# A change to a kernel

A Trainium2 kernel in raw Bass. Each change is traced through the code before it is run; then its result is given, and at the end why.

## The inputs

From the reference program:

~~~python
kernel_name = 'mk_cond_resid_d4_seqx_r4_1e3813'
~~~

The reference program's inputs, by name, type and shape:

~~~text
x: float32 [16, 256, 256]
cond_1024: float32 [16, 256]
L0_cond_Wx: float32 [256, 256]
L0_cond_Wh: float32 [256, 256]
L0_cond_b: float32 [256]
L1_cond_Wx: float32 [256, 1024]
L1_cond_Wh: float32 [256, 1024]
L1_cond_b: float32 [1024]
L2_cond_gate_w: float32 [768, 4]
L2_cond_gate_b: float32 [4]
L2_cond_time_w: float32 [256, 8]
L2_cond_time_b: float32 [8]
L2_cond_ew1: float32 [4, 256, 1024]
L2_cond_eb1: float32 [4, 1024]
L2_cond_ew2: float32 [4, 1024, 256]
L2_cond_eb2: float32 [4, 256]
L2_cond_sw1: float32 [256, 1024]
L2_cond_sb1: float32 [1024]
L2_cond_sw2: float32 [1024, 256]
L2_cond_sb2: float32 [256]
L3_cond_base_up: float32 [256, 256]
L3_cond_base_down: float32 [256, 256]
L3_cond_ln_gamma: float32 [256]
L3_cond_ln_beta: float32 [256]
L3_cond_W1: float32 [256, 256]
L3_cond_bias1: float32 [256]
L3_cond_W2: float32 [256, 8192]
L3_cond_bias2: float32 [8192]
~~~

## The kernel

This version passes the check below. Parts that the changes do not touch are left out, as marked.

~~~python
from contextlib import ExitStack
import concourse.bass as bass
import numpy as np
from concourse import mybir
F32 = mybir.dt.float32
F16 = mybir.dt.float16
I32 = mybir.dt.int32
ALU = mybir.AluOpType
ACT = mybir.ActivationFunctionType
AX_X = mybir.AxisListType.X
P = 128
B, T, D = 16, 256, 256
C = D // P
U = 16
NB = T // U
G = 8
H = 4
E = 4
SHARED = E
F = 1024
M = F // P
R = 8
K3 = 3 * R
Q = 4
HI, LO = 0, 1
# ... lines 26 to 31 left out
HEAD, WRIST = T // 3, 2 * (T // 3)
# ... lines 33 to 35 left out
def build_program(nc, a, out, scratch):
    ctx = ExitStack()
    with ctx:
        def sb(name, shape, dt):
            return ctx.enter_context(nc.sbuf_tensor(name, shape, dt))
        def sem(name):
            return ctx.enter_context(nc.semaphore(name))
        X = sb("X", [P, C, B, T], F32)
# ... lines 44 to 50 left out
        stage = [sb(f"stage{i}", [P, 2048], F32) for i in range(2)]
# ... lines 52 to 62 left out
        XS = seq[:, 11264:12288].rearrange("p (g h c t b) -> p g h c t b", g=2, h=2, c=C, t=G)
# ... lines 64 to 70 left out
        ig = sb("ig", [P, C * B], F32)
        c2 = sb("c2", [P, C * B], F32)
        cell = sb("cell", [P, C * B], F32)
        tc = sb("tc", [P, C * B], F32)
        h2 = sb("h2", [P, C * B], F32)
        gel = sb("gel", [P, 2, 256], F32)
        GH = sb("GH", [P, 4, 2, 256], F16)
        blocksum = sb("blocksum", [P, C * B, NB], F32)
# ... lines 79 to 84 stand in the diff
        time_b = sb("time_b", [P, 2 * E], F32)
        sb1 = sb("sb1", [P, M], F32)
        sb2 = sb("sb2", [P, C], F32)
        eb1 = sb("eb1", [P, E, M], F32)
        eb2 = sb("eb2", [P, E, C], F32)
        condT = sb("condT", [P, C, B], F32)
        cond2 = sb("cond2", [P, C * B], F32)
        silu = sb("silu", [P, C * B], F32)
        tcond = sb("tcond", [P, C * B], F32)
        mod = sb("mod", [P, 2 * E, B], F32)
# ... lines 95 to 103 left out
        lowT = sb("lowT", [P, Q * C, B, R], F32)
        bias2 = sb("bias2", [P, Q * C, R], F32)
        bank = [ctx.enter_context(nc.psum_tensor(f"bank{i}", [P, 512], F32)) for i in range(8)]
        FIG, OB = bank[0:2], bank[2:4]
        RB, HB, YB = bank[4], bank[5:7], bank[7]
        low_bank = HB[0][:, 256:256 + P]
        mid_bank = [bank[0:2], bank[6:8]]
# ... lines 111 to 119 left out
        before = late(E, E, B)
# ... lines 121 to 130 left out
        w2_in = stage[1].rearrange("p (c n) -> p c n", c=C)
        rows = stage[1][:, 0:Q * D].bitcast(F16).rearrange("p (h k i d) -> p h k i d", h=2, k=2, i=4)
        dead = stage[0]
        down, up, upT = [dead[:, i * C * D:(i + 1) * C * D].rearrange("p (c n) -> p c n", c=C) for i in range(3)]
        low = [stage[1][0:K3, 512 * i:512 * (i + 1)].bitcast(F16) for i in range(2)]
# ... lines 136 to 143 left out
        names = """ld_stage0 ld_stage1 ld_small ld_first ld_cond ld_bias ld_rnn
            ld_x0 ld_x1 ld_x2 ld_x3 ld_x4 ld_x5 ld_x6 ld_x7
            ld_updown ld_low0 ld_low1 st_scratch st_out0 st_out1
            a_whi v_wlo g_const v_const pe_x a_x v_x
            pe_cond v_cond a_cond v_gate pe_gate a_gate v_xr v_x2p v_sum
            pe_rx pe_r a_rh  p_rlo p_x1 p_x1h p_x1l
            pe_fig pe_o a_fig a_o v_ig v_c2 a_tc v_hh v_h2 v_hl v_x2
            pe_h a_g v_gh v_gl pe_d pe_y v_y
            pe_mod v_seg v_oh v_wm v_idx v_ln a_ln v_route v_own p_b1 p_bias pe_w2 v_low pe_row a_row v_row
# ... lines 153 to 156 left out
        PIECE = 256
        N_RNN, N_LSTM, N_MATRIX = 1, 16, 8
        LSTM_SPLIT = N_RNN + N_LSTM
        SHARED_SPLIT = LSTM_SPLIT + 2 * N_MATRIX
        ALL_SPLIT = SHARED_SPLIT + 2 * E * N_MATRIX
        def rnn_piece():
            flat = lambda t: t.rearrange("p w c n -> p (w c n)")
            return flat(rnn_raw), S_RNN, flat(RW[:, HI]), flat(RW[:, LO])
        def lstm_piece(i):
            w, c, gate = i // 8, i // 4 % 2, i % 4
            scale = (S_LSTM, S_LSTM / 2)[w] * (2 if gate == 3 else 1)
            at = slice(gate * D, (gate + 1) * D)
            return (stage[w][:, (i % 8) * PIECE:(i % 8 + 1) * PIECE], scale, LW[:, HI, w, c, at], LW[:, LO, w, c, at])
        def shared_piece(i):
            w, at = i // N_MATRIX, slice(i % N_MATRIX * PIECE, (i % N_MATRIX + 1) * PIECE)
            j = 2 * SHARED + w
            return stage[w][:, at], (S_W1, S_W2)[w], WE[:, j, HI, at], WE[:, j, LO, at]
        def expert_piece(j, i):
# ... lines 175 to 181 stand in the diff
            return b * 8 + (16 - 8 * slot)
        cols = lambda name, k: a[name].rearrange("(m p) -> p m", p=P)
        def small_tables(engine):
            small = [(sb1[:, :], cols("L2_cond_sb1", M)), (sb2[:, :], cols("L2_cond_sb2", C)),
                     (gate_w[:, :, :], a["L2_cond_gate_w"].rearrange("(f p) e -> p f e", p=P)),
                     (time_w[:, :, :], a["L2_cond_time_w"].rearrange("(c p) e -> p c e", p=P)),
                     (gate_b[:, :], a["L2_cond_gate_b"].partition_broadcast(P)),
                     (time_b[:, :], a["L2_cond_time_b"].partition_broadcast(P)),
                     (bias2[:, :, :], a["L3_cond_bias2"].rearrange("(g p r) -> p g r", p=P, r=R)),
# ... lines 191 to 194 left out
            for dst, src in small:
                engine.dma_start(dst, src).then_inc(s["ld_small"], 16)
# ... lines 197 to 205 left out
        def _(sp):
            with nc.allow_non_contiguous_dma(reason="small tables, once"):
                sp.dma_start(cond[:, :], a["cond_1024"]).then_inc(s["ld_cond"], 16)
                wide = lambda w: w.rearrange("(c p) n -> p c n", p=P)
                def load_x(half, quarter):
                    some = slice(4 * quarter, 4 * quarter + 4)
                    sp.dma_start(xin[:, half, some, :], a["x"][some, half * P:(half + 1) * P, :].rearrange("b t d -> t b d")
                                 ).then_inc(s[f"ld_x{half * 4 + quarter}"], 16)
                for quarter in range(4):
                    load_x(0, quarter)
                for w, name in enumerate(("L0_cond_Wx", "L0_cond_Wh")):
                    sp.dma_start(rnn_raw[:, w], wide(a[name])).then_inc(s["ld_rnn"], 16)
                sp.wait_ge(s["g_const"], 3)
                for row in (0, 32):
                    sp.dma_start(bias_rows[row:row + 1, 0:4 * D],
                                 a["L1_cond_b"].rearrange("(a n) -> a n", a=1)).then_inc(s["ld_bias"], 16)
                    sp.dma_start(bias_rows[row:row + 1, 4 * D:5 * D],
                                 a["L0_cond_b"].rearrange("(a n) -> a n", a=1)).then_inc(s["ld_bias"], 16)
                for w, name in enumerate(("L1_cond_Wx", "L1_cond_Wh")):
                    sp.dma_start(stage[w][:, :].rearrange("p (c n) -> p c n", c=C), wide(a[name])
                                 ).then_inc(s[f"ld_stage{w}"], 16)
                for quarter in range(4):
                    load_x(1, quarter)
                small_tables(sp)
                sp.wait_ge(s["v_wlo"], N_RNN + N_LSTM // 2)
                sp.dma_start(stage[0][:, :].rearrange("p (c n) -> p c n", c=C), wide(a["L2_cond_sw1"])
                             ).then_inc(s["ld_stage0"], 16)
                sp.wait_ge(s["v_wlo"], LSTM_SPLIT)
# ... lines 234 to 249 stand in the diff
                sp.wait_ge(s["a_row"], 2)
                sp.wait_ge(s["v_row"], 2)
                for q in range(Q):
                    for place, h in enumerate((HI, LO, HI) if q in LEFT else (HI, HI, LO)):
                        row = rows[:, h, q // 2, q % 2 * 2:q % 2 * 2 + 2, :]
                        dst = scratch[place, :, q, :].rearrange("n (i d) -> n i d", i=2)
                        sp.dma_start(dst, row).then_inc(s["st_scratch"], 16)
                sp.wait_ge(s["st_scratch"], N_SCRATCH)
            def load_low(b, slot):
                sp.dma_start(low[slot], scratch[:, bass.ds(b * R, R), :, :].rearrange("h r q d -> h r (q d)")
                             ).then_inc(s[f"ld_low{slot}"], 16)
            def store_out(b, slot):
                sp.wait_ge(s["a_out"], b * 2 + 2)
                sp.dma_start(out[bass.ds(b, 1), :, :].rearrange("o (k p) d -> p (o k) d", p=P),
                             y4[:, slot]).then_inc(s[f"st_out{slot}"], 16)
            def step(b, slot, prev, this, next1, next2):
                if next2:
                    sp.wait_ge(s["pe_e1"], b + 1)
# ... lines 268 to 272 left out
            adapter_steps(sp, step)
            for slot in range(2):
                sp.wait_ge(s[f"st_out{slot}"], 16 * (B // 2))
        @block.gpsimd
        def _(pool):
# ... lines 278 to 285 left out
            def rnn_step(blk, r):
                n = blk * U + r
                slot = r % 2
                x = X[:, :, :, bass.ds(blk * U + r, 1)].rearrange("p c b o -> p (c b o)")
# ... lines 290 to 292 left out
                nc.gpsimd.tensor_tensor(RH[:, slot, LO], rf[:, slot], RH[:, slot, HI], ALU.subtract
                                        ).then_inc(s["p_rlo"], 1)
                nc.gpsimd.tensor_tensor(x1, x, h, ALU.add).then_inc(s["p_x1"], 1)
                xs = XS[:, (r // G) % 2]
                nc.gpsimd.tensor_tensor(xs[:, HI, :, r % G, :],
                                        X[:, :, :, bass.ds(blk * U + r, 1)].rearrange("p c b o -> p c (b o)"),
                                        rf[:, slot], ALU.add).then_inc(s["p_x1h"], 1)
                pool.wait_ge(s["p_x1"], 2 * n + 1)
                pool.wait_ge(s["p_x1h"], n + 1)
                nc.gpsimd.tensor_tensor(xs[:, LO, :, r % G, :], x1s[:, slot], xs[:, HI, :, r % G, :],
                                        ALU.subtract).then_inc(s["p_x1l"], 1)
# ... lines 304 to 307 left out
            with pool.Fori(0, NB - 1) as it:
# ... lines 309 to 313 left out
            for e in range(E):
                hot = oh[:, :, e].rearrange("p k (b o) -> p k b o", o=1).to_broadcast([P, 2, B, M])
                row = eb1[:, e].rearrange("p (k b m) -> p k b m", k=1, b=1).to_broadcast([P, 2, B, M])
                TT(tmp_bm if e else b1sel, hot, row, ALU.mult).then_inc(s["p_b1"], 1)
                steps += 1
                pool.wait_ge(s["p_b1"], steps)
                if e:
                    TT(b1sel, b1sel, tmp_bm, ALU.add).then_inc(s["p_b1"], 1)
# ... lines 322 to 326 left out
            for e in range(E):
                w = wmask[:, e].rearrange("p (o s) b -> p o (s b)", o=1).to_broadcast([P, C, 3 * B])
                row = eb2[:, e].rearrange("p (c o) -> p c o", o=1).to_broadcast([P, C, 3 * B])
                TT(tmp_y if e else flat, w, row, ALU.mult).then_inc(s["p_bias"], 1)
# ... lines 331 to 333 left out
                TT(flat, flat, more, ALU.add).then_inc(s["p_bias"], 1)
                steps += 1
                pool.wait_ge(s["p_bias"], steps)
            pool.wait_ge(s["v_y"], NB + 1)
            with pool.Fori(0, B) as b:
                for seg, (lo, hi_) in enumerate(SEGMENTS):
                    x = X[:, :, bass.ds(b, 1), lo:hi_].rearrange("p c o t -> p c (o t)")
                    y = ybias[:, :, seg, bass.ds(b, 1)].to_broadcast([P, C, hi_ - lo])
                    TT(x, x, y, ALU.add).then_inc(s["p_bias"], 1)
# ... lines 343 to 345 left out
            def x3_lo(b, slot):
                pool.wait_ge(s["a_x3"], b + 1)
                x = X[:, :, bass.ds(b, 1), :].rearrange("p c o t -> p c (o t)")
                TT(X3[:, slot, LO], x, X3[:, slot, HI], ALU.subtract).then_inc(s["p_x3"], 1)
# ... lines 350 to 352 left out
        def _(act):
            act.sem_inc(s["a_g"], M)
            with nc.allow_non_contiguous_dma(reason="small tables, once"):
                for dst, src in ((gamma[:, :], a["L3_cond_ln_gamma"].partition_broadcast(B)),
# ... lines 357 to 359 left out
                    act.dma_start(dst, src).then_inc(s["ld_first"], 16)
# ... lines 361 to 410 left out
            piece = 0
            for r in range(U):
                rnn_step(0, r)
                for _ in range(LSTM_PIECES[r]):
                    if piece % 8 == 0:
                        act.wait_ge(s[f"ld_stage{piece // 8}"], 16)
                    weight_hi(lstm_piece(piece))
                    piece += 1
            def block_steps(it, first, last, matrix=False):
                for u in range(U):
# ... lines 421 to 428 left out
                    if first:
                        if u % N_MATRIX == 0:
                            act.wait_ge(s[f"ld_stage{u // N_MATRIX}"], 32)
# ... lines 432 to 436 left out
                    if matrix and u in EXPERT_WINDOWS:
                        i = EXPERT_WINDOWS.index(u)
                        if i == 0:
                            act.wait_ge(s["ld_stage0"], it * 16 + 32)
# ... lines 441 to 451 left out
            for m in range(M):
                gelu(NB * M + m, m, 1 / S_W1, sb1[:, m:m + 1], HB)
                if m == 1:
                    act.wait_ge(s["v_gate"], 2)
# ... lines 456 to 502 left out
        def _(dve):
            dve.sem_inc(s["v_gh"], M)
            dve.sem_inc(s["v_gl"], M)
            dve.sem_inc(s["v_y"], 1)
            dve.sem_inc(s["v_x3"], 6)
            own = [0]
            def free(ins):
                own[0] += 1
                ins.then_inc(s["v_own"], 1)
            def link(ins):
                free(ins)
                dve.wait_ge(s["v_own"], own[0])
# ... lines 515 to 519 left out
            link(V.reduce_sum(st[:, 0:1], cond[:, :], AX_X))
            link(V.tensor_scalar(st[:, 1:2], st[:, 0:1], 1.0 / D, None, ALU.mult))
            link(V.tensor_scalar(ln[:, :], cond[:, :], st[:, 1:2], None, ALU.subtract))
            link(V.tensor_tensor(sq[:, :], ln[:, :], ln[:, :], ALU.mult))
            link(V.reduce_sum(st[:, 2:3], sq[:, :], AX_X))
            V.tensor_scalar(st[:, 3:4], st[:, 2:3], 1.0 / D, 1e-5, ALU.mult, ALU.add).then_inc(s["v_ln"], 1)
# ... lines 526 to 528 left out
            link(V.scalar_tensor_tensor(ln[:, :], ln[:, :], st[:, 0:1], gamma[:, :], ALU.mult, ALU.mult))
            V.tensor_tensor(ln[:, :], ln[:, :], beta[:, :], ALU.add).then_inc(s["v_ln"], 1)
            dve.wait_ge(s["pe_cond"], 1)
            V.tensor_copy(condT[:].rearrange("p c b -> p (c b)"), bank[4][:, 0:C * B]).then_inc(s["v_cond"], 1)
            dve.wait_ge(s["pe_cond"], 2)
            V.tensor_copy(lnT[:].rearrange("p c b -> p (c b)"), bank[4][:, C * B:2 * C * B]).then_inc(s["v_cond"], 1)
            dve.wait_ge(s["v_cond"], 2)
            flat = condT[:].rearrange("p c b -> p (c b)")
            lasth = lambda H, part: H[:, 1, part].rearrange("p c b -> p (c b)")
            link(V.tensor_scalar(cond2[:], flat, 2.0, None, ALU.mult))
            link(V.tensor_copy(lasth(RH, HI), flat))
            link(V.tensor_tensor(lasth(RH, LO), flat, lasth(RH, HI), ALU.subtract))
            link(V.tensor_copy(lasth(LH, HI), cond2[:]))
            V.tensor_tensor(lasth(LH, LO), cond2[:], lasth(LH, HI), ALU.subtract).then_inc(s["v_cond"], 1)
            dve.wait_ge(s["ld_bias"], 64)
            dve.wait_ge(s["v_const"], 3)
            for lo, hi_, scale in ((0, 3 * D, S_LSTM), (3 * D, 4 * D, 2 * S_LSTM), (4 * D, 5 * D, S_RNN)):
                link(V.tensor_scalar(bias_hi[:, lo:hi_], bias_rows[:, lo:hi_], scale, None, ALU.mult))
                link(V.tensor_copy(bias_pad[0:1, lo:hi_], bias_hi[0:1, lo:hi_]))
                link(V.scalar_tensor_tensor(bias_pad[32:33, lo:hi_], bias_rows[32:33, lo:hi_], scale,
                                            bias_hi[32:33, lo:hi_], ALU.mult, ALU.subtract))
            V.drain().then_inc(s["v_const"], 1)
            def weight_lo(n, piece):
                view, scale, hi, lo = piece
                dve.wait_ge(s["a_whi"], n + 1)
                V.scalar_tensor_tensor(lo, view, scale, hi, ALU.mult, ALU.subtract).then_inc(s["v_wlo"], 1)
            def x_out(half, i):
                dve.wait_ge(s["pe_x"], half * 8 + i + 1)
                V.tensor_copy(x_tiles(half, i), bank[i % 4][:, :].rearrange("p (b t) -> p b t", b=4)
# ... lines 558 to 561 left out
            xcb = X[:].rearrange("p c b t -> p (c b) t")
            xhl = XHL[:].rearrange("p h c b t -> p h (c b) t")
            def split_x(blk, piece):
                c, part_ = piece % C, piece // C
                src = X[:, c, :, bass.ds(blk * U, U)]
                dst = [XR[:, h, c].rearrange("p t b -> p b t") for h in (HI, LO)]
                if part_ == 0:
                    V.tensor_copy(dst[HI], src).then_inc(s["v_xr"], 1)
                else:
                    dve.wait_ge(s["v_xr"], blk * 4 + 2)
                    V.tensor_tensor(dst[LO], src, dst[HI], ALU.subtract).then_inc(s["v_xr"], 1)
            def split_x2(blk, piece):
                at = bass.ds(blk * U, U)
                if piece == 0:
                    dve.wait_ge(s["v_x2"], blk * U + U)
                    V.tensor_copy(xhl[:, HI, :, at], xcb[:, :, at]).then_inc(s["v_x2p"], 1)
                elif piece == 1:
                    dve.wait_ge(s["v_x2p"], blk * 2 + 1)
# ... lines 580 to 586 stand in the diff
                V.scalar_tensor_tensor(xcb[:, :, at], YB[:, :].rearrange("p (a t) -> p a t", t=U), 1 / S_W2,
                                       xcb[:, :, at], ALU.mult, ALU.add).then_inc(s["v_y"], 1)
            def split_g(tile, m):
                dve.wait_ge(s["a_g"], tile + 1)
                dve.wait_ge(s["pe_d"], tile - 3)
                V.tensor_copy(GH[:, m % 4, HI], gel[:, m % 2]).then_inc(s["v_gh"], 1)
                dve.wait_ge(s["v_gh"], tile + 1)
                V.tensor_tensor(GH[:, m % 4, LO], gel[:, m % 2], GH[:, m % 4, HI], ALU.subtract
                                ).then_inc(s["v_gl"], 1)
            def lstm_step(blk, u):
                n = blk * U + u
                slot = u % 2
                hh = LH[:, slot, HI].rearrange("p c b -> p (c b)")
                hl = LH[:, slot, LO].rearrange("p c b -> p (c b)")
                tf, ti, tg = [tfig[:, 2 * k:2 * k + 2, :].rearrange("p c b -> p (c b)") for k in range(3)]
                x = X[:, :, :, bass.ds(blk * U + u, 1)].rearrange("p c b o -> p (c b o)")
                dve.wait_ge(s["a_fig"], n + 1)
                V.scalar_tensor_tensor(fc[:], tf, 1.0, cell[:], ALU.add, ALU.mult)
                V.scalar_tensor_tensor(ig[:], ti, 1.0, tg, ALU.add, ALU.mult).then_inc(s["v_ig"], 1)
                dve.wait_ge(s["v_ig"], n + 1)
                V.tensor_tensor(c2[:], fc[:], ig[:], ALU.add).then_inc(s["v_c2"], 1)
                dve.wait_ge(s["v_c2"], n + 1)
                V.tensor_scalar(cell[:], c2[:], 0.5, None, ALU.mult)
                dve.wait_ge(s["a_tc"], n + 1)
                V.scalar_tensor_tensor(hh, to[:], 1.0, tc[:], ALU.add, ALU.mult).then_inc(s["v_hh"], 1)
                if not isinstance(n, int) or n > 0:
                    dve.wait_ge(s["v_x2"], n)
                V.scalar_tensor_tensor(h2[:], to[:], 1.0, tc[:], ALU.add, ALU.mult).then_inc(s["v_h2"], 1)
# ... lines 615 to 617 left out
                V.scalar_tensor_tensor(x, h2[:], 0.5, x, ALU.mult, ALU.add).then_inc(s["v_x2"], 1)
            dve.wait_ge(s["a_x"], 4)
            dve.wait_ge(s["v_x"], 4)
            for k in range(4):
                split_x(0, k)
            piece = 0
            for r in range(U):
                for _ in range(LSTM_PIECES[r]):
                    weight_lo(N_RNN + piece, lstm_piece(piece))
                    piece += 1
# ... lines 628 to 631 left out
                if r in (1, 2, 3, 4):
                    split_x(1, r - 1)
            cut = [HEAD // U, WRIST // U]
            spans = [(cut[0] * U, HEAD), (HEAD, cut[0] * U + U), (cut[1] * U, WRIST), (WRIST, cut[1] * U + U)]
            counts = [T, T - (WRIST - HEAD), T - HEAD]
            def cut_sums(h):
                if h == HI:
                    dve.wait_ge(s["v_x2p"], 2 * (NB - 1))
# ... lines 640 to 650 stand in the diff
                tail = segsum[:, 2:3, :].to_broadcast([P, 2, C * B])
                link(V.tensor_tensor(gate_in[:, 1:3], segsum[:, 0:2], tail, ALU.add))
                link(V.tensor_tensor(gate_in[:, 0], gate_in[:, 1], segsum[:, 1], ALU.add))
# ... lines 654 to 670 stand in the diff
                bias = bias2[:, bass.ds(g, 1), :].rearrange("p o (r k) -> p (o r) k", k=1).to_broadcast([P, R, B])
                V.tensor_tensor(lowT[:, bass.ds(g, 1)].rearrange("p o b r -> p (o r) b"), z, bias, ALU.add).then_inc(s["v_low"], 1)
            def row_lo(k):
                dve.wait_ge(s["a_row"], k + 1)
                flat = lambda h: rows[:, h, k].rearrange("p i d -> p (i d)")
                V.scalar_tensor_tensor(flat(LO), RB[:, :], S_LOW, flat(HI), ALU.mult, ALU.subtract
                                       ).then_inc(s["v_row"], 1)
            def block_steps(it, first, last, xr, matrix=False):
                for u in range(U):
                    lstm_step(it, u)
                    if last and u in ROW_WINDOWS:
                        row_lo(ROW_WINDOWS.index(u))
# ... lines 683 to 690 stand in the diff
                                split_g(it * M + m, m)
                    if first:
                        weight_lo(LSTM_SPLIT + u, shared_piece(u))
                    if matrix and u == ADD_WINDOW:
                        add_bias(it - 1)
# ... lines 696 to 707 stand in the diff
                block_steps(it, False, False, True, matrix=True)
            with dve.Fori(2 * E + 1, NB - 2) as it:
                block_steps(it, False, False, True)
# ... lines 711 to 725 stand in the diff
            gb = gate_b[:, :].rearrange("p (j o) -> p j o", o=1).to_broadcast([P, E, B])
            link(V.tensor_tensor(lg, zg[:, 0:E], gb, ALU.add))
            link(V.tensor_tensor(lg, lg, mod[:, 0:E], ALU.mult))
            link(V.tensor_tensor(lg, lg, mod[:, E:], ALU.add))
            link(V.reduce_max(g1, last_e(lg), AX_X))
            V.tensor_tensor(lg, lg, every(g1), ALU.subtract).then_inc(s["v_gate"], 1)
            tail_tile = iter(range(M))
            def split_next():
                m = next(tail_tile)
                split_g(NB * M + m, m)
# ... lines 736 to 738 left out
            link(V.reduce_sum(g1, last_e(pr), AX_X))
            link(V.reciprocal(g2, g1))
            link(V.tensor_tensor(pr, pr, every(g2), ALU.mult))
            ahead = pr.rearrange("p (j o) b -> p j o b", o=1).to_broadcast([P, E, E, B])
            ours = pr.rearrange("p (o e) b -> p o e b", o=1).to_broadcast([P, E, E, B])
            link(V.tensor_tensor(before, ahead, ours, ALU.is_gt))
            split_next()
            for e in range(1, E):
                free(V.tensor_tensor(before[:, 0:e, e], pr[:, 0:e], pr[:, e:e + 1].to_broadcast([P, e, B]), ALU.is_ge))
            dve.wait_ge(s["v_own"], own[0])
            link(V.reduce_sum(rank, before.rearrange("p j e b -> p e b j"), AX_X))
            for k in range(2):
                free(V.tensor_scalar(oh_s[:, k], rank, float(k), 1.0 / S_W2, ALU.is_equal, ALU.mult))
                free(V.tensor_scalar(oh[:, k], rank, float(k), None, ALU.is_equal))
            dve.wait_ge(s["v_own"], own[0])
            dve.sem_inc(s["v_oh"], 1)
            split_next()
            link(V.scalar_tensor_tensor(idx_f, oh[:, :, 2], 2.0, oh[:, :, 1], ALU.mult, ALU.add))
            link(V.scalar_tensor_tensor(idx_f, oh[:, :, 3], 3.0, idx_f, ALU.mult, ALU.add))
# ... lines 758 to 760 left out
            link(V.tensor_tensor(w_be, oh[:, 0], oh[:, 1], ALU.add))
            link(V.tensor_tensor(w_be, w_be, pr, ALU.mult))
            link(V.reduce_sum(g1, last_e(w_be), AX_X))
            link(V.tensor_scalar(g1, g1, 1e-8, None, ALU.add))
            split_next()
            link(V.reciprocal(g2, g1))
            link(V.tensor_tensor(w_be, w_be, every(g2), ALU.mult))
            by_seg = lambda t: t.rearrange("p e (o b) -> p e o b", o=1).to_broadcast([P, E, 3, B])
            link(V.tensor_copy(wmask, by_seg(w_be)))
            for e, seg in ((1, 1), (2, 0)):
                free(V.memset(wmask[:, e, seg], 0.0))
            dve.wait_ge(s["v_own"], own[0])
            dve.sem_inc(s["v_wm"], 1)
            split_next()
            for k in range(2):
                free(V.tensor_tensor(wprod[:, k], by_seg(oh_s[:, k]), wmask, ALU.mult))
            dve.wait_ge(s["v_own"], own[0])
            split_next()
            for k in range(2):
                free(V.reduce_sum(wslot[:, k], wprod[:, k].rearrange("p e s b -> p s b e"), AX_X))
            dve.wait_ge(s["v_own"], own[0])
            add_y(NB - 1)
            dve.wait_ge(s["pe_ad"], 1)
            V.tensor_scalar(upT[:].rearrange("p c n -> p (c n)"), bank[5][:, :], S_AD, None, ALU.mult
                            ).then_inc(s["v_ad"], 1)
            V.tensor_scalar(down, down, S_AD, None, ALU.mult).then_inc(s["v_ad"], 1)
            def routed_split(i, n):
                split_g((NB + 1) * M + i * (4 * M) + n, n)
            def routed_out(b, k, seg):
                lo, hi_ = SEGMENTS[seg]
                if seg == 0:
                    dve.wait_ge(s["pe_d"], (NB + 1) * M + b * (2 * M) + (k + 1) * M)
# ... lines 793 to 797 left out
                V.scalar_tensor_tensor(
                    x, [YB, bank[6]][k][:, :].rearrange("p (c t) -> p c t", c=C)[:, :, lo:hi_],
                    wslot[:, k, seg, bass.ds(b, 1)], x, ALU.mult, ALU.add).then_inc(s["v_x3"], 1)
# ... lines 801 to 814 left out
            def add_eff(n, b, slot, first):
# ... lines 816 to 818 left out
                V.tensor_tensor(weff_f[:, slot, n], bank[4 + n][:, :].rearrange("p (c n) -> p c n", c=C),
                                (down, upT)[n], ALU.add).then_inc(s[f"v_e{n}"], 1)
# ... lines 821 to 847 left out
        def _(pe):
            MM = nc.tensor.matmul
# ... lines 850 to 853 left out
            pe.sem_inc(s["pe_h"], M)
            pe.sem_inc(s["pe_d"], M)
# ... lines 856 to 873 left out
            def transpose_x(half, i):
                if i % C == 0:
                    pe.wait_ge(s[f"ld_x{half * 4 + i // C}"], 16)
# ... lines 877 to 889 left out
            def rnn_x(blk):
                pe.wait_ge(s["v_xr"], blk * 4 + 4)
# ... lines 892 to 917 left out
            def lstm_x(bank_, i, tile, group, steps):
                n = (steps.stop - steps.start) * B
                z = bank_[:, i * n:(i + 1) * n]
                MM(z, bias_pad[:, tile * P:(tile + 1) * P], ones_pad[:, 0:n], start=(i == 0), stop=False,
                   skip_group_check=True)
# ... lines 923 to 927 left out
            def o_x(g, i):
                lstm_x(OB[g], i, O_TILES[i], g, slice(0, G))
            def lstm_step(blk, u):
                n = blk * U + u
                old = (u + 1) % 2
                def tile_at(bank_, steps, i, tile):
                    at = i * steps * B + u % steps * B
# ... lines 935 to 939 left out
                for gates, done in ((fig, "pe_fig"), (o, "pe_o")):
                    for z, tile in gates:
                        for c in range(C):
                            for h in (HI, LO):
                                MM(z, LW[:, h, 1, c, tile * P:(tile + 1) * P], LH[:, old, HI, c],
                                   start=False, stop=False, skip_group_check=True)
                    if gates is fig and (not isinstance(n, int) or n > 0):
                        pe.wait_ge(s["v_hl"], n)
                    for z, tile in gates:
                        for c in range(C):
                            last = MM(z, LW[:, HI, 1, c, tile * P:(tile + 1) * P], LH[:, old, LO, c],
                                      start=False, stop=(c == C - 1), skip_group_check=True)
                    last.then_inc(s[done], 1)
            def hidden(tile, w, x, bank_, free):
                free()
# ... lines 955 to 957 left out
            def down_(tile, j, w, first, last_, ybank):
                pe.wait_ge(s["v_gl"], tile + 1)
                for c in range(C):
                    last = three(ybank[:, c * 256:(c + 1) * 256], lambda h: w(h, c),
                                 lambda h: GH[:, j % 4, h], first and c == 0, last_)
                last.then_inc(s["pe_d"], 1)
            def shared_hidden(blk, m):
                tile = blk * M + (M + m)
                def free():
                    if m == 0:
                        pe.wait_ge(s["v_x2p"], blk * 2 + 2)
                    pe.wait_ge(s["a_g"], tile - 1)
                hidden(tile, lambda h, c: SW1[:, h, c, m * P:(m + 1) * P],
                       lambda h, c: XHL[:, h, c, :, bass.ds(blk * U, U)], HB[m % 2], free)
            def shared_down(blk, m):
                if m == 0:
                    pe.wait_ge(s["v_y"], blk + 1)
                down_(blk * M + (M + m), m, lambda h, c: SW2[:, h, m, c * P:(c + 1) * P],
                      m == 0, m == M - 1, YB)
            def low_rank(g, r, tile):
                if r == 0:
                    pe.wait_ge(s["ld_stage1"], g * 16 + 48)
                pe.wait_ge(s["a_g"], tile + 1)
                for c in range(C):
                    last = MM(low_bank[:, r * B:(r + 1) * B], w2_in[:, c, r:8 * P:R], hidT[:, c, :],
                              start=(c == 0), stop=(c == C - 1), skip_group_check=True)
                if r == R - 1:
                    last.then_inc(s["pe_w2"], 1)
            def transpose_low(k):
# ... lines 987 to 989 left out
                else:
                    pe.wait_ge(s["v_row"], k)
# ... lines 992 to 995 left out
            pe.wait_ge(s["v_wlo"], N_RNN)
# ... lines 997 to 1002 left out
                if r in X_STEPS:
                    transpose_x(1, r - X_STEPS[0])
            pe.wait_ge(s["a_rh"], U)
            rnn_x(1)
            pe.wait_ge(s["p_x1l"], U)
            pe.wait_ge(s["v_wlo"], LSTM_SPLIT)
            pe.wait_ge(s["v_x"], 12)
            for i in range(6):
# ... lines 1011 to 1040 stand in the diff
                        pe.wait_ge(s["p_x1l"], it * U + U)
# ... lines 1042 to 1065 stand in the diff
            block_steps(0, True, False, True)
            pe.wait_ge(s["v_wlo"], SHARED_SPLIT)
            with pe.Fori(1, 2 * E + 1) as it:
                block_steps(it, False, False, True, matrix=True)
            with pe.Fori(2 * E + 1, NB - 2) as it:
                block_steps(it, False, False, True)
            block_steps(NB - 2, False, False, False)
            block_steps(NB - 1, False, True, False)
            for j in range(M + 2):
# ... lines 1075 to 1081 stand in the diff
            pe.wait_ge(s["a_g"], (NB + 1) * M)
            for l in range(C):
                for kk in range(C):
                    last = nc.tensor.transpose(bank[5][:, l * 256 + kk * P:l * 256 + (kk + 1) * P],
                                               up[:, kk, l * P:(l + 1) * P], idf[:])
            last.then_inc(s["pe_ad"], 1)
            pe.wait_ge(s["v_idx"], 1)
            pe.wait_ge(s["v_wlo"], ALL_SPLIT)
            we = WE[:].rearrange("p j h n -> p (j h n)")
            def expert_of(b, k):
                return pe.value_load(idx[0:1, k, bass.ds(b, 1)], min_val=0, max_val=E - 1)
            def routed_hidden(b, j, expert):
                m = j % M
                tile = (NB + 1) * M + b * (2 * M) + j
                hidden(tile, lambda h, c: we[:, bass.ds(expert * (4 * C * F) + ((h * C + c) * F + m * P), P)],
                       lambda h, c: XHL[:, h, c, bass.ds(b, 1), :].rearrange("p o t -> p (o t)"),
                       bank[j % 4], lambda: pe.wait_ge(s["a_g"], tile - 3))
            def routed_down(b, j, expert):
# ... lines 1100 to 1102 left out
                down_((NB + 1) * M + b * (2 * M) + j, j,
                      lambda h, c: we[:, bass.ds(expert * (4 * M * D) + (((2 + h) * M + m) * D + c * P), P)],
                      m == 0, m == M - 1, [YB, bank[6]][k])
            def routed_pair(i, last):
                batches = [i * 2, i * 2 + 1]
                experts = [[expert_of(b, k) for k in range(2)] for b in batches]
                if not last:
                    batches.append(i * 2 + 2)
                    experts.append([expert_of(i * 2 + 2, 0)])
# ... lines 1112 to 1116 left out
            first = expert_of(0, 0)
            for j in range(2):
                routed_hidden(0, j, first)
# ... lines 1120 to 1122 left out
            def matrix(n, b, slot, first):
# ... lines 1124 to 1126 left out
                if not first:
                    pe.wait_ge(s[f"v_e{n}"], b)
                for c in range(C):
                    last = MM(bank[4 + n][:, c * 256:(c + 1) * 256], low[slot][:, lq * D + c * P:lq * D + (c + 1) * P],
                              low[slot][:, rq * D:(rq + 1) * D], start=(c == 0), stop=True, skip_group_check=True)
                last.then_inc(s[f"pe_e{n}"], 1)
            def step(b, slot, prev, this, next1, next2):
                if prev:
                    if not isinstance(b, int) or b >= 2:
                        pe.wait_ge(s["a_out"], b * 2 - 2)
                    for tt in range(2):
                        for c in range(C):
                            for h in (HI, LO):
                                last = MM(bank[2 + tt][:, c * P:(c + 1) * P], X3[:, 1 - slot, h, c, tt * P:(tt + 1) * P],
                                          id64[:], start=(c == h == 0), stop=False, skip_group_check=True)
# ... lines 1142 to 1153 left out
                if prev:
                    pe.wait_ge(s["v_mid"], b * 2)
                    pe.wait_ge(s["v_w1"], b)
                    for tt in range(2):
                        for l in range(C):
                            last = three(bank[2 + tt][:, 0:256], lambda h: MH[:, 1 - slot, h, l, tt * P:(tt + 1) * P],
                                         lambda h: weff[:, 1 - slot, 1, h, l, :], False, l == C - 1)
                        last.then_inc(s["pe_out"], 1)
                if next1:
                    matrix(1, b + 1, 1 - slot, False)
                if next2:
                    matrix(0, b + 2, slot, False)
            matrix(0, 0, 0, True)
# ... lines 1167 to 1184 stand in the diff
LEFT = (1, 2)
GELU_TANH_SET = "gelu_apprx_tanh_and_others"
GELU_SET = "gelu_and_others"
def kernel(**inputs):
    import numpy as _np
    import concourse.bacc as _bacc
    from concourse.bass_utils import run_bass_kernel_spmd as _run
    nc = _bacc.Bacc("TRN2", target_bir_lowering=False, num_devices=1)
    arrays, aps = {}, {}
    for name, value in inputs.items():
        v = _np.ascontiguousarray(value)
        arrays[f"in_{name}"] = v
        aps[name] = nc.dram_tensor(f"in_{name}", v.shape, mybir.dt.from_np(v.dtype), kind="ExternalInput").ap()
    out = nc.dram_tensor("out", (B, T, D), F32, kind="ExternalOutput").ap()
    scratch = nc.dram_tensor("scratch", (3, B * R, Q, D), F16, kind="Internal").ap()
# ... lines 1200 to 1202 left out
~~~

## The check

Each version is built for the chip and then run in the instruction-level simulator with its race detector on. The run must end, and the outputs must be finite and agree with the reference within bounds. A version can fail by a data race, a semaphore race, a deadlock, NaN or inf, wrong values, a read of memory that it has not written, or a refusal by the build. The simulator fills memory that was never written with NaN and refuses most reads of bytes that still belong to an earlier tile.

## Change 1, to the kernel above

~~~diff
--- before.py
+++ after.py
@@ -79,6 +79,7 @@
         part = sb("part", [P, 2, 4, C * B], F32)
         segsum = sb("segsum", [P, 3, C * B], F32)
         gate_in = sb("gate_in", [P, 3, C * B], F32)
+        gate_last = sb("gate_last", [P, C, E], F32)
         gate_w = sb("gate_w", [P, 6, E], F32)
         time_w = sb("time_w", [P, C, 2 * E], F32)
         gate_b = sb("gate_b", [P, E], F32)
@@ -175,7 +176,7 @@
             at = slice(i * PIECE, (i + 1) * PIECE)
             part_ = lambda h: WE[:, bass.ds(j, 1), h, at].rearrange("p o n -> p (o n)")
             return stage[0][:, at], S_W1, part_(HI), part_(LO)
-        EXPERT_WINDOWS = (3, 5, 7, 9, 11, 13, 14, 15)
+        EXPERT_WINDOWS = (2, 4, 6, 8, 10, 12, 13, 14)
         def x_tiles(half, i):
             return X[:, i % C, 4 * (i // C):4 * (i // C) + 4, half * P:(half + 1) * P]
         def in_slot(b, slot):
@@ -234,16 +235,20 @@
                 sp.dma_start(stage[1][:, :].rearrange("p (m n) -> p m n", m=M), wide(a["L2_cond_sw2"])
                              ).then_inc(s["ld_stage1"], 16)
                 for j in range(2 * E):
-                    sp.wait_ge(s["v_wlo"], SHARED_SPLIT + j * N_MATRIX if j else LSTM_SPLIT + N_MATRIX)
-                    src = a[("L2_cond_ew1", "L2_cond_ew2")[j % 2]][j // 2]
-                    sp.dma_start(stage[0][:, :].rearrange("p (c n) -> p c n", c=(C, M)[j % 2]), wide(src)
-                                 ).then_inc(s["ld_stage0"], 16)
+                    def load_expert():
+                        sp.wait_ge(s["v_wlo"], SHARED_SPLIT + j * N_MATRIX if j else LSTM_SPLIT + N_MATRIX)
+                        src = a[("L2_cond_ew1", "L2_cond_ew2")[j % 2]][j // 2]
+                        sp.dma_start(stage[0][:, :].rearrange("p (c n) -> p c n", c=(C, M)[j % 2]), wide(src)
+                                     ).then_inc(s["ld_stage0"], 16)
                     if j == 0:
+                        load_expert()
                         sp.wait_ge(s["v_wlo"], SHARED_SPLIT)
                     else:
                         sp.wait_ge(s["pe_w2"], j)
                     sp.dma_start(w2_in, wide(a["L3_cond_W2"])[:, :, j * 1024:(j + 1) * 1024]
                                  ).then_inc(s["ld_stage1"], 16)
+                    if j > 0:
+                        load_expert()
                 sp.wait_ge(s["v_wlo"], ALL_SPLIT)
                 for dst, name in ((down, "L3_cond_base_down"), (up, "L3_cond_base_up")):
                     sp.dma_start(dst, wide(a[name])).then_inc(s["ld_updown"], 16)
@@ -580,7 +585,8 @@
                     V.tensor_tensor(xhl[:, LO, :, at], xcb[:, :, at], xhl[:, HI, :, at], ALU.subtract
                                     ).then_inc(s["v_x2p"], 1)
                 else:
-                    V.reduce_sum(blocksum[:, :, bass.ds(blk, 1)], xcb[:, :, at], AX_X).then_inc(s["v_sum"], 1)
+                    half = slice((piece - 2) * B, (piece - 1) * B)
+                    V.reduce_sum(blocksum[:, half, bass.ds(blk, 1)], xcb[:, half, at], AX_X).then_inc(s["v_sum"], 1)
             def add_y(blk):
                 dve.wait_ge(s["pe_d"], blk * M + 2 * M)
                 at = bass.ds(blk * U, U)
@@ -640,11 +646,12 @@
                 for k, (lo, hi_) in enumerate(spans):
                     free(V.reduce_sum(part[:, h, k, :], xhl[:, h, :, lo:hi_], AX_X))
             def seg_sums():
-                dve.wait_ge(s["v_sum"], NB - 1)
+                dve.wait_ge(s["v_sum"], 2 * (NB - 1))
                 for seg, (lo, hi_) in enumerate(((0, cut[0]), (cut[0] + 1, cut[1]), (cut[1] + 1, NB - 1))):
                     free(V.reduce_sum(segsum[:, seg, :], blocksum[:, :, lo:hi_], AX_X))
+            def seg_sums2():
+                dve.wait_ge(s["v_own"], own[0])
                 link(V.tensor_tensor(part[:, 0], part[:, 0], part[:, 1], ALU.add))
-            def seg_sums2():
                 link(V.tensor_tensor(segsum[:, 0:2], segsum[:, 0:2], part[:, 0, 0:2], ALU.add))
                 link(V.tensor_tensor(segsum[:, 1:3], segsum[:, 1:3], part[:, 0, 2:4], ALU.add))
             def means():
@@ -654,17 +661,25 @@
             def means2():
                 for k in range(3):
                     free(V.tensor_scalar(gate_in[:, k], gate_in[:, k], 1.0 / counts[k], None, ALU.mult))
+                dve.wait_ge(s["v_own"], own[0])
+                dve.sem_inc(s["v_gate"], 1)
+            def silu_cond():
                 dve.wait_ge(s["a_cond"], 3)
                 link(V.scalar_tensor_tensor(silu[:], tcond[:], 1.0, cond2[:], ALU.add, ALU.mult))
                 V.tensor_scalar(silu[:], silu[:], 0.25, None, ALU.mult).then_inc(s["v_seg"], 1)
+            def last_weights():
+                link(V.tensor_scalar(gate_last[:], gate_w[:, 0:C], 1.0 / counts[0], None, ALU.mult))
+                for k in (1, 2):
+                    link(V.scalar_tensor_tensor(gate_last[:], gate_w[:, C * k:C * k + C], 1.0 / counts[k], gate_last[:],
+                                                ALU.mult, ALU.add))
             def modulation():
                 dve.wait_ge(s["pe_mod"], 1)
                 bias = time_b[:, :].rearrange("p (j o) -> p j o", o=1).to_broadcast([P, 2 * E, B])
                 link(V.tensor_tensor(mod[:], zg[:, E:3 * E], bias, ALU.add))
                 link(V.tensor_scalar(mod[:, 0:E], mod[:, 0:E], 1.0, None, ALU.add))
             zg = bank[4][:, 0:12 * B].rearrange("p (j b) -> p j b", b=B)
-            extras = {3: lambda: cut_sums(HI), 5: lambda: cut_sums(LO), 7: seg_sums, 8: seg_sums2, 9: means,
-                      10: means2, 13: modulation}
+            extras = {2: seg_sums, 3: lambda: cut_sums(HI), 4: lambda: cut_sums(LO), 5: seg_sums2, 7: means,
+                      8: means2, 9: last_weights, 1: silu_cond, 15: modulation}
             def add_bias(g):
                 z = low_bank.rearrange("p (r b) -> p r b", r=R)
                 dve.wait_ge(s["pe_w2"], g + 1)
@@ -683,8 +698,8 @@
                     if last and u in extras:
                         extras[u]()
                     if not first:
-                        if u == 0:
-                            for k in range(3):
+                        for k in range(4):
+                            if u == (0 if last else SPLIT_WINDOWS[k]):
                                 split_x2(it - 1, k)
                         for kind, m in FILL[u]:
                             if kind == "h":
@@ -696,12 +711,12 @@
                     if matrix and u in EXPERT_WINDOWS:
                         i = EXPERT_WINDOWS.index(u)
                         weight_lo((it - 1) * N_MATRIX + (SHARED_SPLIT + i), expert_piece(it - 1, i))
-                    if xr and u in (3, 5, 7, 9):
-                        if u == 3:
+                    if xr and u in (4, 6, 8, 10):
+                        if u == 4:
                             dve.wait_ge(s["pe_rx"], it + 2)
-                        split_x(it + 2, (u - 3) // 2)
-                if not first:
-                    add_y(it - 1)
+                        split_x(it + 2, (u - 4) // 2)
+                    if not first and u == U - 1:
+                        add_y(it - 1)
             block_steps(0, True, False, True)
             dve.wait_ge(s["ld_small"], 16 * N_SMALL)
             with dve.Fori(1, 2 * E + 1) as it:
@@ -711,15 +726,8 @@
             block_steps(NB - 2, False, False, False)
             block_steps(NB - 1, False, True, False)
             dve.wait_ge(s["v_x2"], T)
-            for k in (2, 0, 1):
+            for k in (0, 1, 2, 3):
                 split_x2(NB - 1, k)
-            dve.wait_ge(s["v_sum"], NB)
-            last_sum = blocksum[:, :, NB - 1]
-            for k in range(3):
-                free(V.scalar_tensor_tensor(gate_in[:, k], last_sum, 1.0 / counts[k], gate_in[:, k],
-                                            ALU.mult, ALU.add))
-            dve.wait_ge(s["v_own"], own[0])
-            dve.sem_inc(s["v_gate"], 1)
             dve.wait_ge(s["pe_gate"], 1)
             every = lambda t: t.rearrange("p (o b) -> p o b", o=1).to_broadcast([P, E, B])
             last_e = lambda t: t.rearrange("p e b -> p b e")
@@ -1011,30 +1019,40 @@
                 fig_x(0, i)
             for i in range(C):
                 o_x(0, i)
-            def modulation():
-                pe.wait_ge(s["v_seg"], 1)
-                pe.wait_ge(s["v_row"], 2)
-                for e in range(2 * E):
+            def modulation(e):
+                if e == 0:
+                    pe.wait_ge(s["v_seg"], 1)
+                    pe.wait_ge(s["v_row"], 2)
+                for c in range(C):
+                    last = MM(bank[4][:, (E + e) * B:(E + e + 1) * B], time_w[:, c, e:e + 1].to_broadcast([P, P]),
+                              silu[:, c * B:(c + 1) * B], start=(e == 0 and c == 0), stop=(c == C - 1),
+                              skip_group_check=True)
+                if e == 2 * E - 1:
+                    last.then_inc(s["pe_mod"], 1)
+            def logits(e, f):
+                if e == f == 0:
+                    pe.wait_ge(s["v_gate"], 1)
+                MM(bank[4][:, e * B:(e + 1) * B], gate_w[:, f, e:e + 1].to_broadcast([P, P]),
+                   gate_in[:, f // 2, (f % 2) * B:(f % 2 + 1) * B], start=False, stop=False, skip_group_check=True)
+            def last_logits():
+                pe.wait_ge(s["v_sum"], 2 * NB)
+                for e in range(E):
                     for c in range(C):
-                        last = MM(bank[4][:, (E + e) * B:(E + e + 1) * B], time_w[:, c, e:e + 1].to_broadcast([P, P]),
-                                  silu[:, c * B:(c + 1) * B], start=(e == 0 and c == 0), stop=(c == C - 1),
+                        last = MM(bank[4][:, e * B:(e + 1) * B], gate_last[:, c, e:e + 1].to_broadcast([P, P]),
+                                  blocksum[:, c * B:(c + 1) * B, NB - 1], start=False, stop=(c == C - 1),
                                   skip_group_check=True)
-                last.then_inc(s["pe_mod"], 1)
-            def logits():
-                pe.wait_ge(s["v_gate"], 1)
-                for e in range(E):
-                    for f in range(6):
-                        rhs = gate_in[:, f // 2, (f % 2) * B:(f % 2 + 1) * B]
-                        last = MM(bank[4][:, e * B:(e + 1) * B], gate_w[:, f, e:e + 1].to_broadcast([P, P]), rhs,
-                                  start=False, stop=(f == 5), skip_group_check=True)
                 last.then_inc(s["pe_gate"], 1)
             def block_steps(it, first, last, rx, matrix=False):
                 for u in range(U):
                     lstm_step(it, u)
                     if not last:
                         rnn_step(it + 1, u)
-                    elif u == 12:
-                        modulation()
+                    elif u in (7, 8):
+                        for e in range(4 * (u - 7), 4 * (u - 7) + 4):
+                            modulation(e)
+                    elif u in (9, 10, 11, 12, 13, 15):
+                        for e in range(E):
+                            logits(e, u - 9 if u < 15 else 5)
                     elif u in TRANSPOSE_WINDOWS:
                         transpose_low(TRANSPOSE_WINDOWS.index(u))
                     if u == 0:
@@ -1042,24 +1060,26 @@
                     part_ = (u // H + 1) % (U // H)
                     if part_ > 0 or not last:
                         if u == U - H:
-                            pe.wait_ge(s["p_x1l"], it * U + (U + H))
+                            pe.wait_ge(s["p_x1l"], it * U + (U + G))
                         for i in ((0, 1), (2,), (3, 4), (5,))[u % H]:
                             fig_x(part_, i)
-                    if u in (5, 7):
-                        o_x(1, (u - 5) // 2)
-                    if u in (9, 11) and not last:
-                        if u == 9:
-                            pe.wait_ge(s["p_x1l"], it * U + (U + G))
-                        o_x(0, (u - 9) // 2)
+                    if u == 0:
+                        for i in range(C):
+                            o_x(1, i)
+                    if u == U - 1 and not last:
+                        for i in range(C):
+                            o_x(0, i)
                     if not first:
                         for kind, m in FILL[u]:
                             if kind == "h":
                                 shared_hidden(it - 1, m)
                             else:
                                 shared_down(it - 1, m)
-                    if matrix and u in LOW_WINDOWS:
-                        done = [m for kind, m in sum(FILL[:u], []) if kind == "h" and m % 2 == 0][-1]
-                        low_rank(it - 1, LOW_WINDOWS.index(u), (it - 1) * M + (M + done))
+                    if matrix:
+                        for r in range(R):
+                            if LOW_WINDOWS[r] == u:
+                                done = [m for kind, m in sum(FILL[:u], []) if kind == "h" and m % 2 == 0][-1]
+                                low_rank(it - 1, r, (it - 1) * M + (M + done))
                 if rx:
                     pe.wait_ge(s["a_rh"], it * U + 2 * U)
                     rnn_x(it + 2)
@@ -1075,7 +1095,7 @@
                 if j < M:
                     shared_hidden(NB - 1, j)
                 if j == 0:
-                    logits()
+                    last_logits()
                 if j >= 2:
                     shared_down(NB - 1, j - 2)
             pe.wait_ge(s["ld_updown"], 32)
@@ -1167,18 +1187,16 @@
             matrix(0, 1, 1, False)
             matrix(1, 0, 0, True)
             adapter_steps(pe, step)
-_order = [("h", 0), ("h", 1)]
-for _m in range(2, M):
-    _order += [("d", _m - 2), ("h", _m)]
-_order += [("d", M - 2), ("d", M - 1)]
 FILL = [[] for _ in range(U)]
-for _n, _job in enumerate(_order):
-    FILL[min(_n + 1, U - 1)].append(_job)
+for _m in range(M):
+    FILL[max(2 * _m - 1, 1)].append(("h", _m))
+    FILL[min(2 * _m + 2, 14)].append(("d", _m))
 N_SCRATCH = 16 * Q * 3
 N_FIRST, N_SMALL = 4, 15
 LSTM_PIECES = [0, 0, 2, 2] + [1] * 12
 X_STEPS = list(range(4, 12))
-LOW_WINDOWS = (2, 3, 5, 7, 9, 10, 11, 13)
+SPLIT_WINDOWS = (0, 0, 2, 12)
+LOW_WINDOWS = (5, 5, 6, 9, 9, 10, 12, 13)
 ADD_WINDOW = 14
 TRANSPOSE_WINDOWS = (1, 5)
 ROW_WINDOWS = (2, 6)
~~~

### Trace

1. The hunks in order:
- New SBUF tensor `gate_last` [P,2,4] F32, 32 bytes per partition.
- `EXPERT_WINDOWS` moves one window earlier.
- SP loads W2 before the expert matrix for j>0.
- `split_x2` sums the block in two halves, so `v_sum` counts two per block.
- `seg_sums`, `means2` and `silu_cond` are regrouped, `last_weights` is new and `extras` is re-timed.
- `split_x2` follows `SPLIT_WINDOWS`, and `split_x` moves to 4, 6, 8, 10.
- `add_y` moves inside the loop at u=15, and the tail correction of `gate_in` is removed.
- On PE, `modulation` runs at 7 and 8, `logits` at 9–13 and 15, and `last_logits` in the tail, all in bank 4.
- `o_x` moves to u=0 and u=15.
- `FILL` and `LOW_WINDOWS` are new.

2. `FILL` by hand: h0,h1 at 1; d0 at 2; h2 at 3; d1 at 4; up to h7 at 13; d6,d7 at 14. The job order is the old one, but earlier. d0 on PE needs `v_gl` of tile 0, which DVE makes in its window 1 after `split_x2` in window 0. d7 in window 14 needs `split_g` in DVE window 13, which depends only on PE work through window 13. `split_g` waits `pe_d >= tile-3`, and d(m-4) sits at 2m-6, before h(m) at 2m-1. No cycle appears. The ACT gelu placement is left out.

3. Can `low_rank` hit bank 5 while ACT reads it? The windows are 5,5,6,9,9,10,12,13. The `done` values are 2,2,2,4,4,4,6,6. Each waits `a_g >= tile+1`, so the latest even gelu has finished. Even h jobs run only at 1, 3, 7, 11. `add_bias` reads at DVE window 14 after `pe_w2`. The next bank-5 write, h0, waits `v_x2p`, raised later by DVE. This place is ordered.

4. SP reorder. For j=1 it waits `pe_w2 >= 1` (PE window 13 of block 1), loads W2, then waits `v_wlo >= SHARED_SPLIT + 8` (DVE window 14 of block 1). Block 2 on ACT waits `ld_stage0 >= 2*16+32 = 64`: Wx 16, sw1 32, expert 0 48, expert 1 64. PE waits `ld_stage1 >= 1*16+48 = 64`, which also matches. For j=7 both waits are met in block 7. `load_expert` is called within its own trip, so its `j` is current.

5. `v_sum`: blocks 1..15 each run pieces 2 and 3, giving 30, and `seg_sums` waits 2*(16-1)=30. In the last block all four pieces run at u=0, before `seg_sums` at 2. The tail brings 32, equal to `2 * NB`. The halves are 0:16 and 16:32 of C*B=32. Piece 3 at window 12 reads `xcb` before `add_y` at 15 changes it. Counts and values hold.

6. Gate values. The removed tail added last_sum/counts[k] to each `gate_in[k]`. By linearity, `gate_last` is the sum over k of `gate_w[:, 2k:2k+2]/counts[k]`, applied to `blocksum[..., NB-1]`. It is written with `link` at window 9, and PE reads it only after `v_sum >= 32`. `seg_sums2` now opens with a wait on `own[0]`, covering the free sums of windows 2–4. `means2` waits before `sem_inc(v_gate)`, and `logits` waits `v_gate >= 1` at window 9. The second `v_gate` increment still comes after the subtraction of the maximum. `silu_cond` now waits `a_cond >= 3` at window 1; the ACT line raising it is left out.

7. Written bits in bank 4. `modulation(0)` with c=0 has start=True, after `v_row >= 2` (DVE window 6) frees the bank from the transposes at 1 and 5. Later matmuls have start=False. `logits` with f=0 finds clear bits in columns 0:64 and overwrites, then f=1..5 add, and `last_logits` adds the remainder. No second start falls between, so the sums are right.

8. `o_x(1)` at u=0 stands behind the printed wait `p_x1l >= it*U+U`. OB[1] was last read for step 15 of the previous block. `o_x(0)` at u=15 needs `p_x1l >= it*U+U+G`, now taken at u=12, when Pool's first eight steps are reachable. OB[0] is idle after step 7. XS[0] is still read in window 15, where the final next-block `fig_x` already reads it. Pool's waits at lines 290–292 are left out.

9. Bank 4, DVE against PE. DVE in window 15 runs `modulation`: `dve.wait_ge(s["pe_mod"], 1)`, then reads `zg[:, E:3 * E]`, columns 64:192 of bank 4. PE raises `pe_mod` in window 8 and keeps writing bank 4 with `logits` in 9–13 and 15. Are those writes ordered before the read? DVE's `lstm_step` for u=15 waits `a_fig` and `a_tc`, which follow PE's step-15 matmuls. PE matmuls complete in program order, so windows 9–13 are covered.

10. The window-15 batch is different. PE emits `lstm_step(it, 15)`, whose last matmul raises `pe_o`, and only then `logits(e, 5)` for four e, with no increment. DVE waits on nothing PE does after that `pe_o`. Its `add_y` wait on `pe_d` comes later in the window, and d7 precedes this batch anyway. In the other direction, PE's `logits` waits only `v_gate >= 1`, raised at DVE window 8. So a PE write and a DVE read of one bank over all four quadrants are unordered. The columns are disjoint, but the Trainium skill's PSUM page says disjoint columns of one bank × quadrant still collide. Formerly `v_gate` came after DVE's modulation read and ordered this pair.

11. Can time hide it? The four matmuls are short, while DVE must first pass ACT's gate and tanh work and its own step. Actual overlap is unlikely, but no semaphore rules it out. `last_logits` is ordered by `v_sum >= 32`.

12. The counts, values and slots checked above hold, and no printed cycle turns up. The one fault found is the unordered bank-4 pair in the last block: `logits(e, 5)` against DVE's `modulation`. It should be reported as a PSUM bank conflict if the detector judges by ordering. If it judges only actual overlap in time, the version likely passes. The forecast is a data race, with real doubt from that point.

Verdict before the run: it fails with a data race (chance of passing: 45 in 100).

### Result

The version failed with a data race.

~~~text
PsumBankConflict: PSUM bank conflict (core 0): DVE READ(bank4) and the earlier PE WRITE(bank4) both use PSUM bank 4, partitions 0-31, and nothing orders them: the earlier instruction is PE instruction #20408 and engine DVE is only synchronized with PE instructions through #20404.
Prior Instruction I-12653 :  PE Matmult out=[dt.float32@bank4_set+48:[[512, 128], [1, 16]]] in=[dt.float32@gate_in_set+80:[[96, 128], [1, 16]], dt.float32@gate_w_set+23:[[24, 128], [0, 128]]] start_tensor_calc=False stop_tensor_calc=False tile_size=(128, 128) tile_position=(0, 0) 
Current Instruction I-4694 : DVE TensorTensor wait:S[pe_mod]>=1 out=[dt.float32@mod_set:[[128, 128], [1, 128]]] in=[dt.float32@bank4_set+64:[[512, 128], [1, 128]], dt.float32@time_b_set:[[8, 128], [1, 8], [0, 16]]] op=AluOpType.add  update:S[v_own]++1
~~~

## Trying a fix

Steps 9 and 10 found it: PE #20408 writes `bank4` at +48 from `gate_w` +23, so it is `logits(3, 5)` in window 15. DVE is synchronized only through #20404. A repair must put those four writes before step 15's matmuls; window 14 is free in that chain.

~~~diff
--- before.py
+++ after.py
@@ -1051,7 +1051,7 @@
                         for e in range(4 * (u - 7), 4 * (u - 7) + 4):
                             modulation(e)
-                    elif u in (9, 10, 11, 12, 13, 15):
+                    elif u in (9, 10, 11, 12, 13, 14):
                         for e in range(E):
-                            logits(e, u - 9 if u < 15 else 5)
+                            logits(e, u - 9)
                     elif u in TRANSPOSE_WINDOWS:
                         transpose_low(TRANSPOSE_WINDOWS.index(u))
~~~

In window 14 all bank-4 logits precede PE's step 15, whose `pe_fig` reaches DVE through `a_fig` before `modulation` reads. The next bank-4 writes are in `last_logits`, behind `v_sum >= 32`, which DVE raises after that read. No count, space or written bit changes, and `gate_in` has been final since window 8. The remaining risk is a later fault in the tail that the first stop hid. Chance of passing: 88 in 100.

The patched version passed the check.

The run confirms that the order was missing for the window-15 batch. The patched version was not run on a chip. The patch cures the fault without a new wait, and gives up only the empty slot in window 14, where d6 and d7 also stand. "A repair must put those four writes before step 15's matmuls" is too strong: ordering the read before the writes would also serve. That `pe_fig` reaches DVE through `a_fig` rests on left-out ACT lines.

## Why change 1 failed

The rule comes from the message and the Trainium skill's PSUM page: a PE write and a VectorE access in one bank × quadrant need an order between them, in either direction. Before the change, `v_gate` was raised in the tail, behind DVE's bank-4 read and DVE's waits on `v_own` that cover it, so every logit came after that read. On a chip the fault needs overlap in time, which ACT's work in between makes unlikely but does not exclude.

The trace in hindsight. Step 10 decided it, and step 9 correctly cleared windows 9–13. Recounted and agreeing: `v_sum` 30 and 32, `ld_stage0` and `ld_stage1` both 64, `done` values 2,2,2,4,4,4,6,6. The result settles step 12's doubt: the check reports missing ordering. Step 11's timing estimate is neither confirmed nor refuted. Steps 2, 6 and 8 rested partly on left-out ACT and Pool lines; the patched version, which keeps those parts, passed the check.

To carry over. When a semaphore increment is moved earlier, list every access that the old increment also ordered, in PSUM by bank × quadrant for any two of TensorE, VectorE and ScalarE. Check both directions, even where the columns are disjoint.
